# A change to a kernel

A Trainium2 kernel in raw Bass for eight cores. Each change is traced through the code before it is run; then its result is given, and at the end why.

## The inputs

From the reference program:

~~~python
kernel_name = 'mk_prb_d1_jaxref_2048_8f03e5'
def setup_inputs(seed: int = 0):
    np.random.seed(seed)
    _w = jnp.asarray
    def _L0_attn_setup():
        import jax, jax.numpy as jnp
        import numpy as np
        N_HEADS = 16
        D_HEAD = 128
        D_MODEL = 2048
        MAXLEN = 2048
        key = jax.random.key(seed)
        ks = jax.random.split(key, 9)
        b, t = (2, 2048)
        hd = N_HEADS * D_HEAD
        init = 0.02
        return {'x': jax.random.normal(ks[0], (b, t, D_MODEL), dtype=jnp.float32), 'Wq': jax.random.normal(ks[1], (D_MODEL, hd), dtype=jnp.float32) * init, 'bq': jnp.zeros((hd,), dtype=jnp.float32), 'Wk': jax.random.normal(ks[2], (D_MODEL, hd), dtype=jnp.float32) * init, 'bk': jnp.zeros((hd,), dtype=jnp.float32), 'Wv': jax.random.normal(ks[3], (D_MODEL, hd), dtype=jnp.float32) * init, 'bv': jnp.zeros((hd,), dtype=jnp.float32), 'Wo': jax.random.normal(ks[4], (hd, D_MODEL), dtype=jnp.float32) * init, 'bo': jnp.zeros((D_MODEL,), dtype=jnp.float32)}
    _L0_attn_in = _L0_attn_setup()
    def _L0_ffn_setup():
        import jax, jax.numpy as jnp
        import numpy as np
        GROUP_SIZE = 64
        def ternary_quant(w_fp32, g=GROUP_SIZE):
            w = w_fp32.astype(jnp.bfloat16)
            w_g = w.reshape(-1, g)
            scale = jnp.clip(jnp.mean(jnp.abs(w_g), axis=-1, keepdims=True), 1e-08, None)
            q = jnp.clip(jnp.round(w_g / scale), -1, 1)
            w_hat = (q * scale).reshape(w.shape)
            return w + jax.lax.stop_gradient(w_hat - w)
        def rms_norm(x):
            eps = jnp.finfo(x.dtype).eps.astype(jnp.float32)
            xf = x.astype(jnp.float32)
            inv = jax.lax.rsqrt(jnp.mean(xf * xf, axis=-1, keepdims=True) + eps)
            return (xf * inv).astype(x.dtype)
        key = jax.random.key(seed)
        k1, k2, k3 = jax.random.split(key, 3)
        B, S, D = (2, 2048, 2048)
        H = 4 * D
        x = jax.random.normal(k1, (B, S, D), dtype=jnp.float32).astype(jnp.bfloat16)
        w_gate_up = jax.random.normal(k2, (2 * H, D), dtype=jnp.float32) * 0.02
        w_proj = jax.random.normal(k3, (D, H), dtype=jnp.float32) * 0.02
        return {'x': x, 'w_gate_up': w_gate_up, 'w_proj': w_proj}
    _L0_ffn_in = _L0_ffn_setup()
    _d = {
        "L0_attn_x": _L0_attn_in["x"],
        "L0_attn_Wq": _L0_attn_in["Wq"],
        "L0_attn_bq": _L0_attn_in["bq"],
        "L0_attn_Wk": _L0_attn_in["Wk"],
        "L0_attn_bk": _L0_attn_in["bk"],
        "L0_attn_Wv": _L0_attn_in["Wv"],
        "L0_attn_bv": _L0_attn_in["bv"],
        "L0_attn_Wo": _L0_attn_in["Wo"],
        "L0_attn_bo": _L0_attn_in["bo"],
        "L0_ffn_w_gate_up": _L0_ffn_in["w_gate_up"],
        "L0_ffn_w_proj": _L0_ffn_in["w_proj"],
    }
    _x0 = _d["L0_attn_x"]
    _d["L0_attn_x"] = jax.random.normal(jax.random.fold_in(jax.random.key(seed), 1), (4, 2048, 2048), dtype=_x0.dtype)
    del _x0
    return _d
~~~

## The kernel

This version passes the check below. Parts that the changes do not touch are left out, as marked.

~~~python
import numpy as np
import ml_dtypes
import concourse.bass as bass
import concourse.mybir as mybir
from concourse.bass_utils import run_bass_kernel_spmd
BF = ml_dtypes.bfloat16
F32 = mybir.dt.float32
BF16 = mybir.dt.bfloat16
U32 = mybir.dt.uint32
AF = mybir.ActivationFunctionType
AL = mybir.AluOpType
AX = mybir.AxisListType
T = 2048
TQ = 1024
D = 2048
NH = 16
NC_ = 16
FFH = 8192
EPS_LN = 1e-5
EPS_RMS = float(np.finfo(np.float32).eps)
SCL = float(1.0 / np.float32(np.sqrt(np.float64(128))))
BIG = 1.0e30
NGU = 64
NDN = 32
NPR = NGU + NDN
HEAD4 = (("S", 0), ("S", 1), ("S", 2), ("F", 0), ("S", 3), ("S", 4), ("F", 1), ("B", 0),
         ("S", 5), ("F", 2), ("S", 6), ("S", 7), ("A", 0), ("F", 3))
HEAD8 = (("S", 0), ("S", 1), ("F", 0), ("S", 2), ("S", 3), ("F", 1), ("F", 2), ("S", 4), ("F", 3),
         ("B", 0), ("S", 5), ("F", 4), ("S", 6), ("F", 5), ("S", 7), ("F", 6), ("A", 0), ("F", 7))
def pieces(i):
    n = 256 * (i + 1)
    return [n] if i < 4 else [1024, n - 1024]
PIECE0 = [0, 1, 2, 3, 4, 6, 8, 10, 12]
def proj_units():
    units = []
    for b in range(16):
        units += [("V", 0, b), ("V", 1, b)]
    for cc in range(16):
        units += [("Q", cc, 0), ("Q", cc, 1)]
    units += [("K", 0, t) for t in range(4)]
    fills = []
    for h in range(NH):
        k = [("K", h + 1, t) for t in range(4)] if h + 1 < NH else []
        g = {1: 2, 2: 3}.get(h // 4)
        v = [("V", g, 4 * (h % 4) + t) for t in range(4)] if g else []
        f = [u for pair in zip(k, v) for u in pair] if k and v and h % 4 else k + v
        fills.append((len(units), f))
        units += f
    return units, fills
UNITS, FILLS = proj_units()
UNIT_AT = {u: n for n, u in enumerate(UNITS)}
def head_items(h):
    n = len(FILLS[h][1])
    return [x for x in (HEAD8 if n > 4 else HEAD4) if x[0] != "F" or x[1] < n]
def build_nc():
    nc = bass.Bass("TRN2", target_bir_lowering=False, dynamic_dma_scratch_size=8192)
    def din(name, shape, dt=F32):
        return nc.dram_tensor(name, shape, dt, kind="ExternalInput").ap()
# ... lines 59 to 62 left out
    wv_d = din("wv_p", [4, 128, 16 * 512])
    wo_d = din("wo_p", [16, 128, D])
    wf_d = din("wf_p", [NPR, 128, 4096])
    bias_d = din("bias_p", [128, 64])
    mask_d = din("mask_p", [128, 256])
    on4_d = din("on4", [128, 128], BF16)
    out_d = nc.dram_tensor("out", [16, 128, TQ], F32, kind="ExternalOutput").ap()
    acc_d = nc.dram_tensor("accd", [16, 128, TQ], F32, kind="Internal").ap()
    SB = nc.SBUF_PARTITION_SIZE_BYTES
    BASE = 8192 + 512
    KB = 1024
    def at(name, cols, dt, o):
        n = cols * (2 if dt == BF16 else 4)
        assert o >= BASE and o + n <= SB, (name, o, n)
        return nc.alloc_sbuf_tensor_at(name, [128, cols], dt, offset=o)
    o = BASE
    bias = at("bias", 64, F32, o); o += 256
    mask = at("mask", 256, F32, o); o += KB
    on4 = at("on4s", 128, BF16, o); o += 256
    onf = at("onf", 128, F32, o); o += 512
    bqs = at("bqs", 16, F32, o); o += 64
    st = [at("st%d" % i, 24, F32, o + 128 * i) for i in range(2)]; o += 256
    sm = [at("sm%d" % i, 8, F32, o + 32 * i) for i in range(4)]; o += 128
    C2 = o
    silu = [at("silu%d" % i, 512, F32, o + 2 * KB * i) for i in range(2)]; o += 4 * KB
    hsq = at("hsq", 512, F32, o); o += 2 * KB
    acc = at("acc", 1024, F32, o); o += 4 * KB
    gs = at("gs", 256, F32, o); o += KB
    ghi = at("ghi", 256, BF16, o); o += 512
    glo = at("glo", 256, BF16, o); o += 512
    sc = [at("sc%d" % i, 256, BF16, o + 512 * i) for i in range(2)]; o += KB
    RW = o
    w = [at("w%d" % i, 4096, BF16, RW + 8 * KB * i) for i in range(4)]
    a2 = at("a2", 4096, BF16, RW + 32 * KB)
    XO = RW + 40 * KB
    XT = [at("XT_own", 16 * TQ, BF16, XO)]
    HO = XO + 32 * KB
    assert HO + 128 * KB <= SB, (HO, SB)
    Hb = at("Hb", 64 * TQ, BF16, HO)
    V = [at("V%d" % i, 16 * 512, BF16, HO + 16 * KB * i) for i in range(2)]
    PTB = at("PTB", 16 * 512, BF16, HO + 32 * KB)
    WvB = at("WvB", 16 * 512, BF16, HO + 32 * KB)
    WvA = at("WvA", 16 * 512, BF16, HO + 48 * KB)
    XT.append(at("XT_oth", 16 * TQ, BF16, HO + 64 * KB))
    Qb = at("Qb", 16 * TQ, BF16, HO + 96 * KB)
    Xf = [at("Xf%d" % i, D, F32, HO + 96 * KB + 8 * KB * i) for i in range(3)]
    XN = [at("XN%d" % i, D, BF16, HO + 120 * KB + 4 * KB * i) for i in range(2)]
    KT = [at("KT%d" % i, T, BF16, C2 + 4 * KB * i) for i in range(2)]
    Ss = [at("Ss%d" % i, T, F32, RW + 8 * KB * i) for i in range(2)]
    Pb = [at("Pb%d" % i, T, BF16, RW + 16 * KB + 4 * KB * i) for i in range(2)]
    Wk = [at("Wk%d" % i, D, BF16, RW + 24 * KB + 4 * KB * i) for i in range(2)]
    PTA = at("PTA", 8 * 512, BF16, RW + 32 * KB)
    Wq = [at("Wq%d" % i, D, BF16, RW + 4 * KB * i) for i in range(6)]
# ... lines 116 to 121 left out
    PS = nc.alloc_psum_tensor("PS", [128, 4096], F32)
    def bank(n, lo=0, hi=512):
        return PS[:, n * 512 + lo:n * 512 + hi]
    names = ["cst", "misc", "dve", "x_ld0", "x_ld1", "x_ld2", "ln_var", "ln_std", "xn_done",
             "xt_st0", "xt_st1", "pu_mm", "pu_ev", "s_mm", "s_ev", "ex_done", "p_done",
             "pt_st0", "pt_st1", "pv_mm", "o_ev", "om_mm", "om_ev", "g_mm", "red", "hi_done",
             "lo_done", "sc_done", "abs_done", "qt_done", "pr_mm", "gu_mm", "silu_done", "h_done",
             "sq_done", "acc_done", "rms_mm", "rms_std", "inv_done", "dn_mm", "dn_ev",
             "wk_ld0", "wk_ld1", "wv2_ld", "wv3_ld"]
# ... lines 131 to 134 left out
    S = {n: nc.alloc_semaphore(n) for n in names}
    def w_stat(j, u, c):
        k = (u * 16 + c) * 128
        return w[j % 4][:, k:k + 128]
    def pe_unit(e, n):
        kind, a, b = UNITS[n]
        bk = 4 + n % 2
        if n >= 2:
            e.wait_ge(S["pu_ev"], n - 1)
        if kind == "V":
            if a < 2:
                e.wait_ge(S["xt_st%d" % (b % 2)], 16 * (b // 2 + 1))
            else:
                e.wait_ge(S["wv%d_ld" % a], 16)
            wv = WvB if a == 1 else WvA
            xt = XT[b % 2]
            for c in range(16):
                if a < 2 and b == 0 and c % 4 == 0:
                    e.wait_ge(S["wv%s_ld%d" % ("AB"[a], c // 4)], 16)
                ii = e.matmul(bank(bk), xt[:, c * TQ + (b // 2) * 128:c * TQ + (b // 2) * 128 + 128],
                              wv[:, c * 512:(c + 1) * 512], start=(c == 0), stop=(c == 15))
        elif kind == "Q":
            if b == 0:
                e.wait_ge(S["wq_ld%d" % (a % 6)], 16 * (a // 6 + 1))
            for c in range(16):
                mov = XT[b][:, c * TQ:(c + 1) * TQ].rearrange("p (k s) -> p k s", s=128)[:, :, 0:64]
                ii = e.matmul(bank(bk), Wq[a % 6][:, c * 128:(c + 1) * 128], mov,
                              start=(c == 0), stop=(c == 15))
        else:
            if b == 0:
                e.wait_ge(S["wk_ld%d" % (a % 2)], 16 * (a // 2 + 1))
            xt = XT[b // 2]
            for c in range(16):
                k = c * TQ + (b % 2) * 512
                ii = e.matmul(bank(bk), Wk[a % 2][:, c * 128:(c + 1) * 128], xt[:, k:k + 512],
                              start=(c == 0), stop=(c == 15))
        ii.then_inc(S["pu_mm"], 1)
    def pe_logits(e, h, i):
        kt = KT[h % 2]
        q = Qb[:, h * TQ + i * 128:h * TQ + i * 128 + 128]
        if i == 0:
            e.wait_ge(S["pu_ev"], UNIT_AT[("K", h, 3)] + 1)
        col = 0
        for k, n in enumerate(pieces(i)):
            m = 12 * h + PIECE0[i] + k
            if m >= 2:
                e.wait_ge(S["s_ev"], m - 1)
            for lo in range(0, n, 512):
                wd = min(512, n - lo)
                ii = e.matmul(bank(2 * (m % 2) + lo // 512, 0, wd), q,
                              kt[:, col:col + wd], start=True, stop=True)
                col += wd
            ii.then_inc(S["s_mm"], 1)
    def pe_pv(e, h, half):
        g = h // 4
        n = 4 * h + 2 * (half + 1)
        e.wait_ge(S["pu_ev"], UNIT_AT[("V", g, 15)] + 1)
        e.wait_ge(S["pt_st0"], 16 * n)
        e.wait_ge(S["pt_st1"], 16 * n)
        if h:
            e.wait_ge(S["o_ev"], 2 * h - 1 + half)
        last = 7 if half == 0 else 15
        pt = PTB if half else PTA
        for j in range(last + 1):
            i0 = max(0, j // 2 - 4 * half)
            ii = e.matmul(bank(6 + half, i0 * 128, 512),
                          V[g % 2][:, j * 512 + (h % 4) * 128:j * 512 + (h % 4) * 128 + 128],
                          pt[:, j * 512 + i0 * 128:(j + 1) * 512],
                          start=(j == 0), stop=(j == last))
        ii.then_inc(S["pv_mm"], 1)
    def pe_gsum(e, j):
        e.wait_ge(S["hi_done"], j + 1)
        if j >= 2:
            e.wait_ge(S["sc_done"], j - 1)
        e.matmul(bank(6 + j % 2, 0, 256), on4[:, :], ghi[:, :], start=True, stop=False)
        e.wait_ge(S["lo_done"], j + 1)
        e.matmul(bank(6 + j % 2, 0, 256), on4[:, :], glo[:, :], start=False,
                 stop=True).then_inc(S["g_mm"], 1)
    def pe_oproj(e, dd, half, h0, h1):
        for h in range(h0, h1):
            ii = e.matmul(bank(2 * (dd % 3) + half), Wo[dd % 3][:, h * 128:(h + 1) * 128],
                          Qb[:, h * TQ + half * 512:h * TQ + half * 512 + 512],
                          start=(h == 0), stop=(h == 15))
        return ii
    def pe_prog(e):
        for n in range(FILLS[0][0]):
            pe_unit(e, n)
        for h in range(NH):
            for kind, i in head_items(h):
                if kind == "S":
                    pe_logits(e, h, i)
                elif kind == "F":
                    pe_unit(e, FILLS[h][0] + i)
                elif kind == "A":
                    pe_pv(e, h, 0)
                elif h:
                    pe_pv(e, h - 1, 1)
        e.wait_ge(S["o_ev"], 30)
        e.wait_ge(S["pu_ev"], len(UNITS))
        for dd in (2, 0, 1):
            e.wait_ge(S["wo_ld%d" % dd], 16)
            if dd == 0:
                e.wait_ge(S["s_ev"], 12 * NH)
            for half in range(2):
                pe_oproj(e, dd, half, 0, 15)
        pe_pv(e, 15, 1)
        e.wait_ge(S["o_ev"], 32)
        for dd in range(16):
            if dd >= 3:
                e.wait_ge(S["wo_ld%d" % (dd % 3)], 16 * (dd // 3 + 1))
                e.wait_ge(S["om_ev"], 2 * (dd - 3) + 2)
            for half in range(2):
                pe_oproj(e, dd, half, 15 if dd < 3 else 0, 16).then_inc(S["om_mm"], 1)
            if dd == 8:
                pe_gsum(e, 0)
# ... lines 250 to 295 left out
    def act_unit(e, n):
        kind, a, b = UNITS[n]
        bk = 4 + n % 2
        e.wait_ge(S["pu_mm"], n + 1)
        if kind == "V":
            if a >= 2 and b == 0:
                e.wait_ge(S["pv_mm"], 8 * (a - 1))
            ii = e.activation(V[a % 2][:, b * 512:(b + 1) * 512], bank(bk), AF.Copy)
        elif kind == "Q":
            dst = Qb[:, :].rearrange("p (h i c r) -> p h i c r", h=16, i=8, c=16)[:, b::2, :, a, :]
            src = bank(bk).rearrange("p (k r i) -> p k i r", k=8, r=8)
            ii = e.activation(dst, src, AF.Identity, bias=bqs[:, a:a + 1], scale=-SCL)
        else:
            dst = KT[a % 2][:, :].rearrange("p (k s x) -> p k s x", s=2, x=128)
            dst = dst[:, 4 * (b % 2):4 * (b % 2) + 4, b // 2, :]
            src = bank(bk).rearrange("p (k x) -> p k x", x=128)
            ii = e.activation(dst, src, AF.Identity, bias=bias[:, 16 + a:17 + a])
        ii.then_inc(S["pu_ev"], 1)
    def act_std(e, b):
        e.wait_ge(S["ln_var"], b + 1)
        e.activation(sm[b % 2][:, 3:4], sm[b % 2][:, 2:3], AF.Sqrt).then_inc(S["ln_std"], 1)
    def act_exp(e, n):
        h, i = n // 8, n % 8
        nk = 256 * (i + 1)
        e.wait_ge(S["s_ev"], 12 * h + PIECE0[i + 1])
        e.activation(Ss[n % 2][:, 0:nk], Ss[n % 2][:, 0:nk], AF.Exp, bias=sm[n % 2][:, 4:5],
                     scale=-1.0, accum_out=sm[n % 2][:, 5:6]).then_inc(S["ex_done"], 1)
    def act_o(e, h, half):
        e.wait_ge(S["pv_mm"], 2 * h + half + 1)
        e.activation(Qb[:, h * TQ + half * 512:h * TQ + half * 512 + 512], bank(6 + half),
                     AF.Identity, bias=bias[:, 32 + h:33 + h]).then_inc(S["o_ev"], 1)
    def act_abs(e, j):
        e.wait_ge(S["w_ld%d" % (j % 4)], 16 * (j // 4 + 1))
        if j:
            e.wait_ge(S["qt_done"], j)
        e.activation(a2[:, :], w[j % 4][:, :], AF.Abs, scale=2.0).then_inc(S["abs_done"], 1)
    def act_hi(e, j):
        e.wait_ge(S["red"], j + 1)
        if j:
            e.wait_ge(S["g_mm"], j)
        e.activation(ghi[:, :], gs[:, :], AF.Copy).then_inc(S["hi_done"], 1)
    def act_silu(e, n):
        bk = 2 * ((n + 1) % 3)
        e.wait_ge(S["gu_mm"], n + 1)
        if n >= 2:
            e.wait_ge(S["h_done"], n - 1)
        e.activation(silu[n % 2][:, :], bank(bk), AF.Silu).then_inc(S["silu_done"], 1)
    def act_sq(e, n):
        j, half = n // 2, n % 2
# ... lines 345 to 347 left out
        e.activation(hsq[:, :], Hb[:, j * TQ + half * 512:j * TQ + half * 512 + 512],
                     AF.Square).then_inc(S["sq_done"], 1)
    def act_prog(e):
        e.wait_ge(S["cst"], 48)
        e.activation(bqs[:, :], bias[:, 0:16], AF.Copy, scale=-SCL).then_inc(S["misc"], 1)
        e.wait_ge(S["misc"], 1)
        for b in range(4):
            act_std(e, b)
        for b in range(16):
            act_unit(e, 2 * b)
            act_unit(e, 2 * b + 1)
            if b + 4 < 16:
                act_std(e, b + 4)
        for n in range(32, FILLS[0][0]):
            act_unit(e, n)
        for h in range(NH):
            for kind, i in head_items(h):
                if kind == "S":
                    act_exp(e, 8 * h + i)
                elif kind == "F":
                    act_unit(e, FILLS[h][0] + i)
                elif kind == "A":
                    act_o(e, h, 0)
                elif h:
                    act_o(e, h - 1, 1)
        act_o(e, 15, 1)
        act_abs(e, 0)
        act_hi(e, 0)
        act_abs(e, 1)
        act_hi(e, 1)
        for j in range(NGU):
            if j:
                act_silu(e, 2 * j - 1)
            act_hi(e, j + 2)
            if j:
                act_sq(e, 2 * j - 1)
            act_silu(e, 2 * j)
            act_abs(e, j + 2)
            act_sq(e, 2 * j)
        act_silu(e, 2 * NGU - 1)
        act_hi(e, NGU + 2)
        act_sq(e, 2 * NGU - 1)
        act_abs(e, NGU + 2)
        e.wait_ge(S["rms_mm"], 1)
        e.wait_ge(S["dve"], dve_at["eps"])
        for half in range(2):
            ii = e.activation(inv[:, half * 512:(half + 1) * 512], bank(half), AF.Sqrt,
                              bias=sm[2][:, 0:1], scale=1.0 / FFH)
        ii.then_inc(S["rms_std"], 1)
        for j in range(NGU + 3, NPR):
            act_hi(e, j)
            act_abs(e, j)
    chain = [0]
    dve_at = {}
    def own(e, ii):
        ii.then_inc(S["dve"], 1)
        chain[0] += 1
        e.wait_ge(S["dve"], chain[0])
    def dve_ln(e, b):
        xf, s, m = Xf[b % 3], st[b % 2], sm[b % 2]
        e.wait_ge(S["x_ld%d" % (b % 3)], 16 * (b // 3 + 1))
        for k in range(4):
            ii = e.bn_stats(s[:, 6 * k:6 * k + 6], xf[:, k * 512:(k + 1) * 512])
        own(e, ii)
        if b >= 2:
            e.wait_ge(S["xn_done"], b - 1)
        own(e, e.bn_aggr(m[:, 0:2], s[:, :]))
        e.tensor_scalar(m[:, 2:3], m[:, 1:2], EPS_LN, None, AL.add).then_inc(S["ln_var"], 1)
        e.wait_ge(S["ln_std"], b + 1)
        own(e, e.reciprocal(m[:, 6:7], m[:, 3:4]))
        if b >= 2:
            e.wait_ge(S["xt_st%d" % (b % 2)], 16 * (b // 2))
        e.tensor_scalar(XN[b % 2][:, :], xf[:, :], m[:, 0:1], m[:, 6:7], AL.subtract,
                        AL.mult).then_inc(S["xn_done"], 1)
    def dve_evict(e, n):
        h, i = n // 8, n % 8
        s, m = Ss[n % 2], sm[n % 2]
        nk = 256 * (i + 1)
        ps = pieces(i)
        p0 = 12 * h + PIECE0[i]
        start = BIG
        col = 0
        if n >= 2:
            e.wait_ge(S["p_done"], n - 1)
        for k, c in enumerate(ps):
            src = 1024 * ((p0 + k) % 2)
            e.wait_ge(S["s_mm"], p0 + k + 1)
            lastp = k == len(ps) - 1
            c0 = c - 256 if lastp else c
            if lastp:
                ii = e.tensor_tensor(s[:, nk - 256:nk], PS[:, src + c0:src + c], mask[:, :],
                                     AL.add)
            if c0:
                ii = e.tensor_scalar(s[:, col:col + c0], PS[:, src:src + c0], 1.0, start,
                                     AL.mult, AL.min, accum_out=m[:, 6 + k:7 + k])
                start = m[:, 6 + k:7 + k]
            if lastp:
                own(e, ii)
                e.tensor_scalar(s[:, nk - 256:nk], s[:, nk - 256:nk], 1.0, start, AL.mult,
                                AL.min, accum_out=m[:, 4:5]).then_inc(S["s_ev"], 1)
            else:
                ii.then_inc(S["s_ev"], 1)
                e.wait_ge(S["s_ev"], p0 + k + 1)
            col += c
    def dve_norm(e, n):
        nk = 256 * (n % 8 + 1)
        m = sm[n % 2]
        e.wait_ge(S["ex_done"], n + 1)
        own(e, e.reciprocal(m[:, 3:4], m[:, 5:6]))
        if n >= 2:
            e.wait_ge(S["pt_st%d" % (n % 2)], 16 * (n // 2))
        e.tensor_scalar(Pb[n % 2][:, 0:nk], Ss[n % 2][:, 0:nk], m[:, 3:4], None,
                        AL.mult).then_inc(S["p_done"], 1)
    def dve_red(e, j):
        e.wait_ge(S["w_ld%d" % (j % 4)], 16 * (j // 4 + 1))
        if j:
            e.wait_ge(S["lo_done"], j)
            e.wait_ge(S["hi_done"], j)
        e.tensor_reduce(gs[:, :].rearrange("p (u m) -> p u m", u=2),
                        w[j % 4][:, :].rearrange("p (u c m) -> p u m c", u=2, c=16),
                        AX.X, AL.add, apply_absolute_value=True).then_inc(S["red"], 1)
    def dve_scale(e, j):
        e.wait_ge(S["g_mm"], j + 1)
# ... lines 471 to 490 left out
        j, half = n // 2, n % 2
        bk = 2 * ((n + 1) % 3)
# ... lines 493 to 499 left out
        half = n % 2
# ... lines 501 to 504 left out
    def dve_om(e, dd):
        for half in range(2):
            hs = slice(half * 512, (half + 1) * 512)
            e.wait_ge(S["om_mm"], 2 * dd + half + 1)
            if half == 0:
                e.wait_ge(S["xr_ld%d" % (dd % 2)], 16 * (dd // 2 + 1))
                if dd >= 2:
                    e.wait_ge(S["ev_st%d" % (dd % 2)], 16 * (dd // 2))
            e.scalar_tensor_tensor(ev[dd % 2][:, hs], bank(2 * (dd % 3) + half),
                                   bias[:, 48 + dd:49 + dd], xr[dd % 2][:, hs],
                                   AL.add, AL.add).then_inc(S["om_ev"], 1)
    def dve_out(e, dd):
        for half in range(2):
# ... lines 518 to 526 left out
            e.tensor_tensor(ost[dd % 3][:, hs], ost[dd % 3][:, hs], act_[dd % 3][:, hs],
                            AL.add).then_inc(S["dn_ev"], 1)
    def dve_prog(e):
        e.memset(onf[:, :], 1.0)
        own(e, e.memset(sm[2][:, 0:1], EPS_RMS))
        dve_at["eps"] = chain[0]
        e.wait_ge(S["cst"], 48)
        for b in range(16):
            dve_ln(e, b)
        for h in range(NH):
            for kind, i in head_items(h):
                if kind == "S":
                    n = 8 * h + i
                    dve_evict(e, n)
                    if n:
                        dve_norm(e, n - 1)
        dve_norm(e, 127)
        for dd in range(16):
            dve_om(e, dd)
            if dd == 4:
                e.memset(acc[:, :], 0.0).then_inc(S["acc_done"], 1)
                dve_red(e, 0)
            if dd == 8:
                dve_scale(e, 0)
                dve_quant(e, 0)
            if dd == 10:
                dve_red(e, 1)
            if dd == 13:
                dve_scale(e, 1)
        for j in range(NPR):
            if j + 2 < NPR:
                dve_red(e, j + 2)
            if 0 < j <= NGU:
                dve_h(e, 2 * j - 1)
            if j + 1 < NPR:
                dve_quant(e, j + 1)
            if 0 < j <= NGU:
                dve_acc(e, 2 * j - 1)
            if j + 2 < NPR:
                dve_scale(e, j + 2)
            if j < NGU:
                dve_h(e, 2 * j)
                dve_acc(e, 2 * j)
            if j == NGU:
                e.wait_ge(S["rms_std"], 1)
                e.reciprocal(inv[:, :], inv[:, :]).then_inc(S["inv_done"], 1)
            if j > NGU and (j - NGU) % 2 == 0:
                dve_out(e, (j - NGU) // 2 - 1)
        dve_out(e, 15)
    def pool_wk(e, h):
        if h >= 2:
            e.wait_ge(S["pu_mm"], UNIT_AT[("K", h - 2, 3)] + 1)
        e.dma_start(out=Wk[h % 2][:, :], in_=wk_d[h]).then_inc(S["wk_ld%d" % (h % 2)], 16)
    def pool_w(e, j):
        if j >= 4:
            e.wait_ge(S["gu_mm"] if j - 4 < NGU else S["dn_mm"],
                      2 * (j - 4) + 2 if j - 4 < NGU else j - 4 - NGU + 1)
        e.dma_start(out=w[j % 4][:, :].rearrange("p (u n) -> p u n", u=2),
                    in_=wf_d[j].rearrange("p (u n) -> p u n", u=2)).then_inc(
            S["w_ld%d" % (j % 4)], 16)
# ... lines 587 to 591 left out
    def pool_wv(e, tile, g, q, sem):
        e.dma_start(out=tile[:, q * 2048:(q + 1) * 2048],
                    in_=wv_d[g][:, q * 2048:(q + 1) * 2048]).then_inc(S[sem], 16)
    def pool_prog(e):
        for q in range(4):
            pool_wv(e, WvA, 0, q, "wvA_ld%d" % q)
        for q in range(4):
            pool_wv(e, WvB, 1, q, "wvB_ld%d" % q)
        for cc in range(16):
            if cc >= 6:
                e.wait_ge(S["pu_mm"], UNIT_AT[("Q", cc - 6, 1)] + 1)
            e.dma_start(out=Wq[cc % 6][:, :], in_=wq_d[cc]).then_inc(S["wq_ld%d" % (cc % 6)], 16)
        pool_wk(e, 0)
        pool_wk(e, 1)
        for h in range(NH):
            if h == 1:
                e.dma_start(out=WvA[:, :].rearrange("p (u n) -> p u n", u=4),
                            in_=wv_d[2].rearrange("p (u n) -> p u n", u=4)).then_inc(
                    S["wv2_ld"], 16)
            if h == 7:
                e.wait_ge(S["pu_mm"], UNIT_AT[("V", 2, 15)] + 1)
                e.dma_start(out=WvA[:, :].rearrange("p (u n) -> p u n", u=4),
                            in_=wv_d[3].rearrange("p (u n) -> p u n", u=4)).then_inc(
                    S["wv3_ld"], 16)
            if h + 2 < NH:
                pool_wk(e, h + 2)
        e.wait_ge(S["pu_mm"], len(UNITS))
        for dd in range(3):
            e.dma_start(out=Wo[dd][:, :], in_=wo_d[dd]).then_inc(S["wo_ld%d" % dd], 16)
        e.wait_ge(S["p_done"], 128)
        pool_w(e, 0)
        pool_w(e, 1)
        e.wait_ge(S["pt_st0"], 16 * 64)
        e.wait_ge(S["pt_st1"], 16 * 64)
        for dd in range(3, 16):
            e.wait_ge(S["om_mm"], 2 * (dd - 3) + 2)
            e.dma_start(out=Wo[dd % 3][:, :], in_=wo_d[dd]).then_inc(S["wo_ld%d" % (dd % 3)], 16)
            if dd == 8:
# ... lines 630 to 639 left out
    def sp_prog(e):
        e.dma_start(out=bias[:, :], in_=bias_d).then_inc(S["cst"], 16)
        e.dma_start(out=mask[:, :], in_=mask_d).then_inc(S["cst"], 16)
        e.dma_start(out=on4[:, :], in_=on4_d).then_inc(S["cst"], 16)
        for b in range(3):
            e.dma_start(out=Xf[b][:, :], in_=x_d[b]).then_inc(S["x_ld%d" % b], 16)
        for b in range(16):
# ... lines 647 to 652 left out
        for n in range(128):
            h, i = n // 8, n % 8
            half, k = i // 4, i % 4
            nb = 2 * (i + 1)
            e.wait_ge(S["p_done"], n + 1)
            if h and k == 0:
                e.wait_ge(S["pv_mm"], 2 * h - 1 + half)
            pt = (PTB if half else PTA)[:, :].rearrange("p (j q) -> p j q", q=512)
            e.dma_start(out=pt[:, 0:nb, k * 128:(k + 1) * 128], in_=Pb[n % 2][:, 0:nb * 128],
                        transpose=True).then_inc(S["pt_st%d" % (n % 2)], 16)
            if n == 124:
                e.wait_ge(S["pu_mm"], len(UNITS))
                for dd in range(2):
                    e.dma_start(out=xr[dd][:, :], in_=xt_d[dd]).then_inc(S["xr_ld%d" % dd], 16)
        for dd in range(16):
            e.wait_ge(S["om_ev"], 2 * dd + 2)
            e.dma_start(out=acc_d[dd], in_=ev[dd % 2][:, :]).then_inc(S["ev_st%d" % (dd % 2)], 16)
            if dd + 2 < 16:
# ... lines 671 to 688 left out
        def _(v):
            dve_prog(v)
        @block.tensor
        def _(t):
            pe_prog(t)
        @block.scalar
        def _(s):
            act_prog(s)
        @block.gpsimd
        def _(g):
            pool_prog(g)
        @block.sync
        def _(sy):
            sp_prog(sy)
    return nc
def offsets(half):
    c = np.arange(16).reshape(2, 8)
    c = c[::-1] if half else c
    return (16 * np.arange(8)[None, None, :] + c[:, :, None]).reshape(-1)
def host_prep(inputs):
    x = np.asarray(inputs["L0_attn_x"], np.float32)
    def rows(m):
        return np.asarray(m, np.float32).reshape(128, 16, -1)
    def tiles(m, order):
        t = m.reshape(128, 16, -1, 128)[:, :, order, :]
        return np.ascontiguousarray(t.transpose(2, 0, 1, 3)).reshape(len(order), 128, -1)
# ... lines 715 to 724 left out
    wf = np.concatenate([g, p], axis=0)
    bq = np.asarray(inputs["L0_attn_bq"], np.float32).reshape(16, 128)
    bk = np.asarray(inputs["L0_attn_bk"], np.float32).reshape(16, 128)
    bv = np.asarray(inputs["L0_attn_bv"], np.float32).reshape(16, 128)
    bo = np.asarray(inputs["L0_attn_bo"], np.float32).reshape(16, 128)
    on4 = np.kron(np.eye(32), np.ones((4, 4))).astype(BF)
    shared = {}
    for half in range(2):
# ... lines 733 to 735 left out
        later = off[None, :] > off[:, None]
        mask = np.zeros((128, 256), np.float32)
# ... lines 738 to 740 left out
        own = np.concatenate([128 * (2 * i + half) + off for i in range(8)])
        blocks = np.concatenate([128 * h + off for h in heads])
        shared[half] = ({
            "wq_p": tiles(wq, chunks), "wk_p": tiles(wk, heads),
            "wv_p": np.ascontiguousarray(v).reshape(4, 128, -1),
            "wo_p": np.ascontiguousarray(wo[heads].transpose(2, 1, 0, 3)).reshape(16, 128, -1),
            "wf_p": wf, "mask_p": mask, "on4": on4,
            "bias_p": np.ascontiguousarray(
                np.concatenate([bq[chunks], bk[heads], bv[heads], bo], axis=0).T),
        }, own, blocks)
    maps, owns = [], []
    for core in range(8):
        b, half = core // 2, core % 2
        m, own, blocks = shared[half]
# ... lines 755 to 770 left out
~~~

## The check

Each version is built for the chip and then run in the instruction-level simulator with its race detector on. The run must end, and the outputs must be finite and agree with the reference within bounds. A version can fail by a data race, a semaphore race, a deadlock, NaN or inf, wrong values, a read of memory that it has not written, or a refusal by the build. The simulator fills memory that was never written with NaN and refuses most reads of bytes that still belong to an earlier tile.

## Change 1, to the kernel above

~~~diff
--- before.py
+++ after.py
@@ -23,10 +23,7 @@
 NGU = 64
 NDN = 32
 NPR = NGU + NDN
-HEAD4 = (("S", 0), ("S", 1), ("S", 2), ("F", 0), ("S", 3), ("S", 4), ("F", 1), ("B", 0),
-         ("S", 5), ("F", 2), ("S", 6), ("S", 7), ("A", 0), ("F", 3))
-HEAD8 = (("S", 0), ("S", 1), ("F", 0), ("S", 2), ("S", 3), ("F", 1), ("F", 2), ("S", 4), ("F", 3),
-         ("B", 0), ("S", 5), ("F", 4), ("S", 6), ("F", 5), ("S", 7), ("F", 6), ("A", 0), ("F", 7))
+VFILL = (3, 3, 3, 3, 2, 2, 2, 3, 3, 3, 3, 2, 0, 0, 0, 0)
 def pieces(i):
     n = 256 * (i + 1)
     return [n] if i < 4 else [1024, n - 1024]
@@ -38,20 +35,35 @@
     for cc in range(16):
         units += [("Q", cc, 0), ("Q", cc, 1)]
     units += [("K", 0, t) for t in range(4)]
+    later = [("V", g, t) for g in (2, 3) for t in range(16)]
     fills = []
     for h in range(NH):
         k = [("K", h + 1, t) for t in range(4)] if h + 1 < NH else []
-        g = {1: 2, 2: 3}.get(h // 4)
-        v = [("V", g, 4 * (h % 4) + t) for t in range(4)] if g else []
-        f = [u for pair in zip(k, v) for u in pair] if k and v and h % 4 else k + v
+        v, later = later[:VFILL[h]], later[VFILL[h]:]
+        f = [u for pair in zip(k, v) for u in pair] + k[len(v):]
+        if h == 6:
+            f = k + v
         fills.append((len(units), f))
         units += f
     return units, fills
 UNITS, FILLS = proj_units()
 UNIT_AT = {u: n for n, u in enumerate(UNITS)}
 def head_items(h):
-    n = len(FILLS[h][1])
-    return [x for x in (HEAD8 if n > 4 else HEAD4) if x[0] != "F" or x[1] < n]
+    spread = [("F", u, x) for u in range(len(FILLS[h][1])) for x in range(2)]
+    slots = [("S", i, k) for i in range(8) for k in range(len(pieces(i)))]
+    cost = [pieces(i)[k] + 400 for _, i, k in slots]
+    out, done, put = [], 0, 0
+    for n, item in enumerate(slots):
+        out.append(item)
+        done += cost[n]
+        if n in (5, 6) and h:
+            out.append(("B", n - 5, 0))
+        while put < len(spread) * done // sum(cost):
+            out.append(spread[put])
+            put += 1
+        if n == 9:
+            out.append(("A", 0, 0))
+    return out
 def build_nc():
     nc = bass.Bass("TRN2", target_bir_lowering=False, dynamic_dma_scratch_size=8192)
     def din(name, shape, dt=F32):
@@ -64,7 +76,8 @@
     wo_d = din("wo_p", [16, 128, D])
     wf_d = din("wf_p", [NPR, 128, 4096])
     bias_d = din("bias_p", [128, 64])
-    mask_d = din("mask_p", [128, 256])
+    mask_d = din("mask_p", [128, 256], BF16)
+    ident_d = din("ident", [128, 128], BF16)
     on4_d = din("on4", [128, 128], BF16)
     out_d = nc.dram_tensor("out", [16, 128, TQ], F32, kind="ExternalOutput").ap()
     acc_d = nc.dram_tensor("accd", [16, 128, TQ], F32, kind="Internal").ap()
@@ -77,12 +90,13 @@
         return nc.alloc_sbuf_tensor_at(name, [128, cols], dt, offset=o)
     o = BASE
     bias = at("bias", 64, F32, o); o += 256
-    mask = at("mask", 256, F32, o); o += KB
+    mask = at("mask", 256, BF16, o); o += 512
+    ident = at("ident_s", 128, BF16, o); o += 256
     on4 = at("on4s", 128, BF16, o); o += 256
     onf = at("onf", 128, F32, o); o += 512
     bqs = at("bqs", 16, F32, o); o += 64
-    st = [at("st%d" % i, 24, F32, o + 128 * i) for i in range(2)]; o += 256
     sm = [at("sm%d" % i, 8, F32, o + 32 * i) for i in range(4)]; o += 128
+    eps = at("eps", 8, F32, o); o += 32
     C2 = o
     silu = [at("silu%d" % i, 512, F32, o + 2 * KB * i) for i in range(2)]; o += 4 * KB
     hsq = at("hsq", 512, F32, o); o += 2 * KB
@@ -91,7 +105,9 @@
     ghi = at("ghi", 256, BF16, o); o += 512
     glo = at("glo", 256, BF16, o); o += 512
     sc = [at("sc%d" % i, 256, BF16, o + 512 * i) for i in range(2)]; o += KB
+    o = max(o, C2 + 13 * KB + 512)
     RW = o
+    st = [at("st%d" % i, 24, F32, RW + 32 * KB + 128 * i) for i in range(2)]
     w = [at("w%d" % i, 4096, BF16, RW + 8 * KB * i) for i in range(4)]
     a2 = at("a2", 4096, BF16, RW + 32 * KB)
     XO = RW + 40 * KB
@@ -108,8 +124,9 @@
     Xf = [at("Xf%d" % i, D, F32, HO + 96 * KB + 8 * KB * i) for i in range(3)]
     XN = [at("XN%d" % i, D, BF16, HO + 120 * KB + 4 * KB * i) for i in range(2)]
     KT = [at("KT%d" % i, T, BF16, C2 + 4 * KB * i) for i in range(2)]
-    Ss = [at("Ss%d" % i, T, F32, RW + 8 * KB * i) for i in range(2)]
-    Pb = [at("Pb%d" % i, T, BF16, RW + 16 * KB + 4 * KB * i) for i in range(2)]
+    V.append(at("V2", 16 * 512, BF16, RW))
+    Pb = [at("P%d" % i, 1280 + 256 * i, BF16,
+             [C2 + 8 * KB, C2 + 10 * KB + 512, RW + 16 * KB, RW + 20 * KB][i]) for i in range(4)]
     Wk = [at("Wk%d" % i, D, BF16, RW + 24 * KB + 4 * KB * i) for i in range(2)]
     PTA = at("PTA", 8 * 512, BF16, RW + 32 * KB)
     Wq = [at("Wq%d" % i, D, BF16, RW + 4 * KB * i) for i in range(6)]
@@ -123,8 +140,8 @@
     def bank(n, lo=0, hi=512):
         return PS[:, n * 512 + lo:n * 512 + hi]
     names = ["cst", "misc", "dve", "x_ld0", "x_ld1", "x_ld2", "ln_var", "ln_std", "xn_done",
-             "xt_st0", "xt_st1", "pu_mm", "pu_ev", "s_mm", "s_ev", "ex_done", "p_done",
-             "pt_st0", "pt_st1", "pv_mm", "o_ev", "om_mm", "om_ev", "g_mm", "red", "hi_done",
+             "xt_st0", "xt_st1", "pu_mm", "pu_ev", "s_mm", "mx_done", "ex_done", "p_done",
+             "pt_st0", "pt_st1", "pt_st2", "pt_st3", "pv_mm", "o_ev", "om_mm", "om_ev", "g_mm", "red", "hi_done",
              "lo_done", "sc_done", "abs_done", "qt_done", "pr_mm", "gu_mm", "silu_done", "h_done",
              "sq_done", "acc_done", "rms_mm", "rms_std", "inv_done", "dn_mm", "dn_ev",
              "wk_ld0", "wk_ld1", "wv2_ld", "wv3_ld"]
@@ -136,19 +153,19 @@
     def w_stat(j, u, c):
         k = (u * 16 + c) * 128
         return w[j % 4][:, k:k + 128]
-    def pe_unit(e, n):
+    def pe_unit(e, n, c0, c1):
         kind, a, b = UNITS[n]
         bk = 4 + n % 2
-        if n >= 2:
+        if c0 == 0 and n >= 2:
             e.wait_ge(S["pu_ev"], n - 1)
         if kind == "V":
             if a < 2:
                 e.wait_ge(S["xt_st%d" % (b % 2)], 16 * (b // 2 + 1))
-            else:
+            elif b == 0:
                 e.wait_ge(S["wv%d_ld" % a], 16)
             wv = WvB if a == 1 else WvA
             xt = XT[b % 2]
-            for c in range(16):
+            for c in range(c0, c1):
                 if a < 2 and b == 0 and c % 4 == 0:
                     e.wait_ge(S["wv%s_ld%d" % ("AB"[a], c // 4)], 16)
                 ii = e.matmul(bank(bk), xt[:, c * TQ + (b // 2) * 128:c * TQ + (b // 2) * 128 + 128],
@@ -156,52 +173,59 @@
         elif kind == "Q":
             if b == 0:
                 e.wait_ge(S["wq_ld%d" % (a % 6)], 16 * (a // 6 + 1))
-            for c in range(16):
+            for c in range(c0, c1):
                 mov = XT[b][:, c * TQ:(c + 1) * TQ].rearrange("p (k s) -> p k s", s=128)[:, :, 0:64]
                 ii = e.matmul(bank(bk), Wq[a % 6][:, c * 128:(c + 1) * 128], mov,
                               start=(c == 0), stop=(c == 15))
         else:
-            if b == 0:
+            if b == 0 and c0 == 0:
                 e.wait_ge(S["wk_ld%d" % (a % 2)], 16 * (a // 2 + 1))
             xt = XT[b // 2]
-            for c in range(16):
+            for c in range(c0, c1):
                 k = c * TQ + (b % 2) * 512
                 ii = e.matmul(bank(bk), Wk[a % 2][:, c * 128:(c + 1) * 128], xt[:, k:k + 512],
                               start=(c == 0), stop=(c == 15))
-        ii.then_inc(S["pu_mm"], 1)
-    def pe_logits(e, h, i):
+        if c1 == 16:
+            ii.then_inc(S["pu_mm"], 1)
+    def pe_logits(e, h, i, k):
         kt = KT[h % 2]
         q = Qb[:, h * TQ + i * 128:h * TQ + i * 128 + 128]
         if i == 0:
             e.wait_ge(S["pu_ev"], UNIT_AT[("K", h, 3)] + 1)
-        col = 0
-        for k, n in enumerate(pieces(i)):
-            m = 12 * h + PIECE0[i] + k
-            if m >= 2:
-                e.wait_ge(S["s_ev"], m - 1)
-            for lo in range(0, n, 512):
-                wd = min(512, n - lo)
-                ii = e.matmul(bank(2 * (m % 2) + lo // 512, 0, wd), q,
-                              kt[:, col:col + wd], start=True, stop=True)
-                col += wd
-            ii.then_inc(S["s_mm"], 1)
-    def pe_pv(e, h, half):
+        m = 12 * h + PIECE0[i] + k
+        b0 = 2 * (m % 2)
+        n = pieces(i)[k]
+        last = k == len(pieces(i)) - 1
+        if m >= 2:
+            e.wait_ge(S["ex_done"], m - 1)
+        for lo in range(0, n, 512):
+            wd = min(512, n - lo)
+            ii = e.matmul(bank(b0 + lo // 512, 0, wd), q,
+                          kt[:, 1024 * k + lo:1024 * k + lo + wd], start=True,
+                          stop=not (last and lo + wd == n))
+        if last:
+            lo = n - 256
+            ii = e.matmul(bank(b0 + lo // 512, lo % 512, lo % 512 + 256), ident[:, :], mask[:, :],
+                          start=False, stop=True)
+        ii.then_inc(S["s_mm"], 1)
+    def pe_pv(e, h, half, j0, j1):
         g = h // 4
-        n = 4 * h + 2 * (half + 1)
-        e.wait_ge(S["pu_ev"], UNIT_AT[("V", g, 15)] + 1)
-        e.wait_ge(S["pt_st0"], 16 * n)
-        e.wait_ge(S["pt_st1"], 16 * n)
-        if h:
-            e.wait_ge(S["o_ev"], 2 * h - 1 + half)
         last = 7 if half == 0 else 15
+        if j0 == 0:
+            e.wait_ge(S["pu_ev"], UNIT_AT[("V", g, 15)] + 1)
+            for x in range(4):
+                e.wait_ge(S["pt_st%d" % x], 16 * (2 * h + half + 1))
+            if h:
+                e.wait_ge(S["o_ev"], 2 * h - 1 + half)
         pt = PTB if half else PTA
-        for j in range(last + 1):
+        for j in range(j0, j1):
             i0 = max(0, j // 2 - 4 * half)
             ii = e.matmul(bank(6 + half, i0 * 128, 512),
-                          V[g % 2][:, j * 512 + (h % 4) * 128:j * 512 + (h % 4) * 128 + 128],
+                          V[g % 3][:, j * 512 + (h % 4) * 128:j * 512 + (h % 4) * 128 + 128],
                           pt[:, j * 512 + i0 * 128:(j + 1) * 512],
                           start=(j == 0), stop=(j == last))
-        ii.then_inc(S["pv_mm"], 1)
+        if j1 == last + 1:
+            ii.then_inc(S["pv_mm"], 1)
     def pe_gsum(e, j):
         e.wait_ge(S["hi_done"], j + 1)
         if j >= 2:
@@ -218,26 +242,26 @@
         return ii
     def pe_prog(e):
         for n in range(FILLS[0][0]):
-            pe_unit(e, n)
+            pe_unit(e, n, 0, 16)
         for h in range(NH):
-            for kind, i in head_items(h):
+            for kind, i, k in head_items(h):
                 if kind == "S":
-                    pe_logits(e, h, i)
+                    pe_logits(e, h, i, k)
                 elif kind == "F":
-                    pe_unit(e, FILLS[h][0] + i)
+                    pe_unit(e, FILLS[h][0] + i, 8 * k, 8 * k + 8)
                 elif kind == "A":
-                    pe_pv(e, h, 0)
-                elif h:
-                    pe_pv(e, h - 1, 1)
+                    pe_pv(e, h, 0, 0, 8)
+                else:
+                    pe_pv(e, h - 1, 1, 8 * i, 8 * i + 8)
         e.wait_ge(S["o_ev"], 30)
         e.wait_ge(S["pu_ev"], len(UNITS))
         for dd in (2, 0, 1):
             e.wait_ge(S["wo_ld%d" % dd], 16)
             if dd == 0:
-                e.wait_ge(S["s_ev"], 12 * NH)
+                e.wait_ge(S["ex_done"], 12 * NH)
             for half in range(2):
                 pe_oproj(e, dd, half, 0, 15)
-        pe_pv(e, 15, 1)
+        pe_pv(e, 15, 1, 0, 16)
         e.wait_ge(S["o_ev"], 32)
         for dd in range(16):
             if dd >= 3:
@@ -298,9 +322,9 @@
         bk = 4 + n % 2
         e.wait_ge(S["pu_mm"], n + 1)
         if kind == "V":
-            if a >= 2 and b == 0:
-                e.wait_ge(S["pv_mm"], 8 * (a - 1))
-            ii = e.activation(V[a % 2][:, b * 512:(b + 1) * 512], bank(bk), AF.Copy)
+            if a == 3 and b == 0:
+                e.wait_ge(S["pv_mm"], 8)
+            ii = e.activation(V[a % 3][:, b * 512:(b + 1) * 512], bank(bk), AF.Copy)
         elif kind == "Q":
             dst = Qb[:, :].rearrange("p (h i c r) -> p h i c r", h=16, i=8, c=16)[:, b::2, :, a, :]
             src = bank(bk).rearrange("p (k r i) -> p k i r", k=8, r=8)
@@ -314,12 +338,19 @@
     def act_std(e, b):
         e.wait_ge(S["ln_var"], b + 1)
         e.activation(sm[b % 2][:, 3:4], sm[b % 2][:, 2:3], AF.Sqrt).then_inc(S["ln_std"], 1)
-    def act_exp(e, n):
-        h, i = n // 8, n % 8
-        nk = 256 * (i + 1)
-        e.wait_ge(S["s_ev"], 12 * h + PIECE0[i + 1])
-        e.activation(Ss[n % 2][:, 0:nk], Ss[n % 2][:, 0:nk], AF.Exp, bias=sm[n % 2][:, 4:5],
-                     scale=-1.0, accum_out=sm[n % 2][:, 5:6]).then_inc(S["ex_done"], 1)
+    def act_exp(e, h, i, k):
+        n = 8 * h + i
+        p = 12 * h + PIECE0[i] + k
+        c, m = pieces(i)[k], sm[n % 4]
+        if k == 0 and n >= 4:
+            e.wait_ge(S["pt_st%d" % (n % 4)], 16 * (n // 4))
+        e.wait_ge(S["mx_done"], p + 1)
+        if k:
+            e.activation(m[:, 5:6], m[:, 0:1], AF.Exp, bias=m[:, 2:3], scale=-1.0)
+        e.activation(Pb[n % 4][:, 1024 * k:1024 * k + c],
+                     PS[:, 1024 * (p % 2):1024 * (p % 2) + c], AF.Exp,
+                     bias=m[:, 2 * k:2 * k + 1], scale=-1.0,
+                     accum_out=m[:, 3 + k:4 + k]).then_inc(S["ex_done"], 1)
     def act_o(e, h, half):
         e.wait_ge(S["pv_mm"], 2 * h + half + 1)
         e.activation(Qb[:, h * TQ + half * 512:h * TQ + half * 512 + 512], bank(6 + half),
@@ -348,7 +379,7 @@
         e.activation(hsq[:, :], Hb[:, j * TQ + half * 512:j * TQ + half * 512 + 512],
                      AF.Square).then_inc(S["sq_done"], 1)
     def act_prog(e):
-        e.wait_ge(S["cst"], 48)
+        e.wait_ge(S["cst"], 64)
         e.activation(bqs[:, :], bias[:, 0:16], AF.Copy, scale=-SCL).then_inc(S["misc"], 1)
         e.wait_ge(S["misc"], 1)
         for b in range(4):
@@ -361,14 +392,15 @@
         for n in range(32, FILLS[0][0]):
             act_unit(e, n)
         for h in range(NH):
-            for kind, i in head_items(h):
+            for kind, i, k in head_items(h):
                 if kind == "S":
-                    act_exp(e, 8 * h + i)
+                    act_exp(e, h, i, k)
                 elif kind == "F":
-                    act_unit(e, FILLS[h][0] + i)
+                    if k:
+                        act_unit(e, FILLS[h][0] + i)
                 elif kind == "A":
                     act_o(e, h, 0)
-                elif h:
+                elif i:
                     act_o(e, h - 1, 1)
         act_o(e, 15, 1)
         act_abs(e, 0)
@@ -392,7 +424,7 @@
         e.wait_ge(S["dve"], dve_at["eps"])
         for half in range(2):
             ii = e.activation(inv[:, half * 512:(half + 1) * 512], bank(half), AF.Sqrt,
-                              bias=sm[2][:, 0:1], scale=1.0 / FFH)
+                              bias=eps[:, 0:1], scale=1.0 / FFH)
         ii.then_inc(S["rms_std"], 1)
         for j in range(NGU + 3, NPR):
             act_hi(e, j)
@@ -419,45 +451,35 @@
             e.wait_ge(S["xt_st%d" % (b % 2)], 16 * (b // 2))
         e.tensor_scalar(XN[b % 2][:, :], xf[:, :], m[:, 0:1], m[:, 6:7], AL.subtract,
                         AL.mult).then_inc(S["xn_done"], 1)
-    def dve_evict(e, n):
+    def dve_min(e, h, i, k):
+        n = 8 * h + i
+        p = 12 * h + PIECE0[i] + k
+        m = sm[n % 4]
+        if k == 0 and n >= 4:
+            e.wait_ge(S["p_done"], n - 3)
+        e.wait_ge(S["s_mm"], p + 1)
+        ii = e.tensor_reduce(m[:, k:k + 1], PS[:, 1024 * (p % 2):1024 * (p % 2) + pieces(i)[k]],
+                             AX.X, AL.min)
+        if k:
+            own(e, ii)
+            ii = e.tensor_tensor(m[:, 2:3], m[:, 0:1], m[:, 1:2], AL.min)
+        ii.then_inc(S["mx_done"], 1)
+    def dve_norm(e, n):
         h, i = n // 8, n % 8
-        s, m = Ss[n % 2], sm[n % 2]
-        nk = 256 * (i + 1)
-        ps = pieces(i)
-        p0 = 12 * h + PIECE0[i]
-        start = BIG
-        col = 0
-        if n >= 2:
-            e.wait_ge(S["p_done"], n - 1)
-        for k, c in enumerate(ps):
-            src = 1024 * ((p0 + k) % 2)
-            e.wait_ge(S["s_mm"], p0 + k + 1)
-            lastp = k == len(ps) - 1
-            c0 = c - 256 if lastp else c
-            if lastp:
-                ii = e.tensor_tensor(s[:, nk - 256:nk], PS[:, src + c0:src + c], mask[:, :],
-                                     AL.add)
-            if c0:
-                ii = e.tensor_scalar(s[:, col:col + c0], PS[:, src:src + c0], 1.0, start,
-                                     AL.mult, AL.min, accum_out=m[:, 6 + k:7 + k])
-                start = m[:, 6 + k:7 + k]
-            if lastp:
-                own(e, ii)
-                e.tensor_scalar(s[:, nk - 256:nk], s[:, nk - 256:nk], 1.0, start, AL.mult,
-                                AL.min, accum_out=m[:, 4:5]).then_inc(S["s_ev"], 1)
-            else:
-                ii.then_inc(S["s_ev"], 1)
-                e.wait_ge(S["s_ev"], p0 + k + 1)
-            col += c
-    def dve_norm(e, n):
-        nk = 256 * (n % 8 + 1)
-        m = sm[n % 2]
-        e.wait_ge(S["ex_done"], n + 1)
-        own(e, e.reciprocal(m[:, 3:4], m[:, 5:6]))
-        if n >= 2:
-            e.wait_ge(S["pt_st%d" % (n % 2)], 16 * (n // 2))
-        e.tensor_scalar(Pb[n % 2][:, 0:nk], Ss[n % 2][:, 0:nk], m[:, 3:4], None,
-                        AL.mult).then_inc(S["p_done"], 1)
+        nk, m, pb = 256 * (i + 1), sm[n % 4], Pb[n % 4]
+        e.wait_ge(S["ex_done"], 12 * h + PIECE0[i + 1])
+        if i < 4:
+            own(e, e.reciprocal(m[:, 7:8], m[:, 3:4]))
+            e.tensor_scalar(pb[:, 0:nk], pb[:, 0:nk], m[:, 7:8], None, AL.mult).then_inc(
+                S["p_done"], 1)
+        else:
+            own(e, e.scalar_tensor_tensor(m[:, 6:7], m[:, 3:4], m[:, 5:6], m[:, 4:5], AL.mult,
+                                          AL.add))
+            own(e, e.reciprocal(m[:, 7:8], m[:, 6:7]))
+            own(e, e.tensor_tensor(m[:, 1:2], m[:, 7:8], m[:, 5:6], AL.mult))
+            e.tensor_scalar(pb[:, 1024:nk], pb[:, 1024:nk], m[:, 7:8], None, AL.mult)
+            e.tensor_scalar(pb[:, 0:1024], pb[:, 0:1024], m[:, 1:2], None, AL.mult).then_inc(
+                S["p_done"], 1)
     def dve_red(e, j):
         e.wait_ge(S["w_ld%d" % (j % 4)], 16 * (j // 4 + 1))
         if j:
@@ -528,18 +550,17 @@
                             AL.add).then_inc(S["dn_ev"], 1)
     def dve_prog(e):
         e.memset(onf[:, :], 1.0)
-        own(e, e.memset(sm[2][:, 0:1], EPS_RMS))
+        own(e, e.memset(eps[:, 0:1], EPS_RMS))
         dve_at["eps"] = chain[0]
-        e.wait_ge(S["cst"], 48)
+        e.wait_ge(S["cst"], 64)
         for b in range(16):
             dve_ln(e, b)
         for h in range(NH):
-            for kind, i in head_items(h):
+            for kind, i, k in head_items(h):
                 if kind == "S":
-                    n = 8 * h + i
-                    dve_evict(e, n)
-                    if n:
-                        dve_norm(e, n - 1)
+                    dve_min(e, h, i, k)
+                    if k == 0 and (h or i):
+                        dve_norm(e, 8 * h + i - 1)
         dve_norm(e, 127)
         for dd in range(16):
             dve_om(e, dd)
@@ -598,17 +619,18 @@
         for q in range(4):
             pool_wv(e, WvB, 1, q, "wvB_ld%d" % q)
         for cc in range(16):
+            if cc == 10:
+                e.wait_ge(S["pu_mm"], 32)
+                e.dma_start(out=WvA[:, :].rearrange("p (u n) -> p u n", u=4),
+                            in_=wv_d[2].rearrange("p (u n) -> p u n", u=4)).then_inc(
+                    S["wv2_ld"], 16)
             if cc >= 6:
                 e.wait_ge(S["pu_mm"], UNIT_AT[("Q", cc - 6, 1)] + 1)
             e.dma_start(out=Wq[cc % 6][:, :], in_=wq_d[cc]).then_inc(S["wq_ld%d" % (cc % 6)], 16)
         pool_wk(e, 0)
         pool_wk(e, 1)
         for h in range(NH):
-            if h == 1:
-                e.dma_start(out=WvA[:, :].rearrange("p (u n) -> p u n", u=4),
-                            in_=wv_d[2].rearrange("p (u n) -> p u n", u=4)).then_inc(
-                    S["wv2_ld"], 16)
-            if h == 7:
+            if h == 6:
                 e.wait_ge(S["pu_mm"], UNIT_AT[("V", 2, 15)] + 1)
                 e.dma_start(out=WvA[:, :].rearrange("p (u n) -> p u n", u=4),
                             in_=wv_d[3].rearrange("p (u n) -> p u n", u=4)).then_inc(
@@ -621,8 +643,8 @@
         e.wait_ge(S["p_done"], 128)
         pool_w(e, 0)
         pool_w(e, 1)
-        e.wait_ge(S["pt_st0"], 16 * 64)
-        e.wait_ge(S["pt_st1"], 16 * 64)
+        for x in range(4):
+            e.wait_ge(S["pt_st%d" % x], 16 * 32)
         for dd in range(3, 16):
             e.wait_ge(S["om_mm"], 2 * (dd - 3) + 2)
             e.dma_start(out=Wo[dd % 3][:, :], in_=wo_d[dd]).then_inc(S["wo_ld%d" % (dd % 3)], 16)
@@ -640,6 +662,7 @@
     def sp_prog(e):
         e.dma_start(out=bias[:, :], in_=bias_d).then_inc(S["cst"], 16)
         e.dma_start(out=mask[:, :], in_=mask_d).then_inc(S["cst"], 16)
+        e.dma_start(out=ident[:, :], in_=ident_d).then_inc(S["cst"], 16)
         e.dma_start(out=on4[:, :], in_=on4_d).then_inc(S["cst"], 16)
         for b in range(3):
             e.dma_start(out=Xf[b][:, :], in_=x_d[b]).then_inc(S["x_ld%d" % b], 16)
@@ -658,8 +681,8 @@
             if h and k == 0:
                 e.wait_ge(S["pv_mm"], 2 * h - 1 + half)
             pt = (PTB if half else PTA)[:, :].rearrange("p (j q) -> p j q", q=512)
-            e.dma_start(out=pt[:, 0:nb, k * 128:(k + 1) * 128], in_=Pb[n % 2][:, 0:nb * 128],
-                        transpose=True).then_inc(S["pt_st%d" % (n % 2)], 16)
+            e.dma_start(out=pt[:, 0:nb, k * 128:(k + 1) * 128], in_=Pb[n % 4][:, 0:nb * 128],
+                        transpose=True).then_inc(S["pt_st%d" % (n % 4)], 16)
             if n == 124:
                 e.wait_ge(S["pu_mm"], len(UNITS))
                 for dd in range(2):
@@ -744,7 +767,8 @@
             "wq_p": tiles(wq, chunks), "wk_p": tiles(wk, heads),
             "wv_p": np.ascontiguousarray(v).reshape(4, 128, -1),
             "wo_p": np.ascontiguousarray(wo[heads].transpose(2, 1, 0, 3)).reshape(16, 128, -1),
-            "wf_p": wf, "mask_p": mask, "on4": on4,
+            "wf_p": wf, "mask_p": mask.astype(BF), "ident": np.eye(128).astype(BF),
+            "on4": on4,
             "bias_p": np.ascontiguousarray(
                 np.concatenate([bq[chunks], bk[heads], bv[heads], bo], axis=0).T),
         }, own, blocks)
~~~

### Trace

1. The diff in order.
   - `VFILL` and `proj_units` re-spread V groups 2 and 3 over heads. `head_items` now gives triples, with fills and B in halves.
   - `mask` becomes BF16; `ident` and `eps` are new; `st` moves to RW+32K; RW gets a floor.
   - `Ss` goes. `V2` sits at RW. Four `Pb` replace two.
   - `s_ev` goes; `mx_done`, `pt_st2` and `pt_st3` arrive.
   - PE: split units, the mask added by a matmul, split pv.
   - ACT: exp straight from PSUM. DVE: `dve_min` and a new `dve_norm`.
   - Pool: wv2 load at cc 10, wv3 load at h 6. SP: one more constant load, `pt_st%4`. Host: `ident`, bf16 mask.

2. Space. Constants were 256+1024+256+512+64+256+128 = 2496 bytes. Now they are 256+512+256+256+512+64+128+32 = 2016. The block from C2 was 13312 and is floored at 13824. RW = 8704+2016+13824 = 24544, and HO+128K = 24544+204800 = 229344, against 229312 before. The Trainium skill's SBUF page gives 224 KiB, 229376 bytes, per partition: 32 to spare. C2 = 10720 and RW are multiples of 32, as are the Pb offsets, so the DMA transpose's alignment holds.

3. Do the Pb tiles hold their rows? Slot x serves i = x and x+4, so at most 256(x+5) = 1280+256x columns, exactly the allocation. P0 spans C2+8K to 10.5K, P1 to 13.5K = RW, P2 RW+16K to 19.5K, P3 RW+20K to 24K. KT ends at C2+8K, Wk starts at RW+24K. Disjoint.

4. Schedule. `VFILL` sums to 32: group 2 ends in head 5 (12+2+2), group 3 runs heads 6 to 11. The slots are 12: i=0..3 at 0..3, then i=4 at 4,5 up to i=7 at 10,11. At slot 11 `done` equals the sum, so every fill is put, each unit's halves in order. PE, ACT and DVE walk the same list; ACT takes a unit at k=1 and the B output at i=1.

5. Logit PSUM. i=0: n=256, `start=True` on columns 0..256, then the mask with `start=False` on the same ones. i=2: n=768, the second piece fills bank b0+1 columns 0..256, and lo=512 puts the mask there. i=3: lo=768, bank b0+1 columns 256..512, already written by that bank's matmul. i=7: pieces 1024 and 1024, only the second masked. All accumulations hit freshly written columns. `ident.T @ mask` returns mask; the zeros times a bf16 1e30-sized value stay zero, assuming the unseen mask lines still use finite BIG.

6. Could PE overwrite a bank still being read? Piece m waits `ex_done >= m-1`, so the exp of m-2 is done. That exp followed `mx_done`, raised after the DVE reduce. One increment per piece on each, 12 per head. DVE and ACT work on one bank pair only in turn. This closes for m=2, m=12h and m=191; the o-projection waits 192 before banks 0 to 3.

7. Softmax arithmetic. Logits are negated, so min is the right statistic. Piece 0 uses bias m0; piece 1 uses m2=min(m0,m1). ACT forms m5 = exp(m2-m0). `dve_norm` forms m3*m5+m4, inverts it to m7, scales piece 1 by m7 and piece 0 by m1 = m7*m5. Consistent. For i<4 only m3 and m7 are used.

8. Same-engine visibility on DVE. m1's reduce passes through `own` before the tensor_tensor; m0 came from an earlier DVE instruction, behind that wait too. Each scalar in `dve_norm` goes through `own`. m5 is an ACT result whose instruction precedes the exp that raises `ex_done`; ACT is a strict FIFO per the Trainium skill's PSUM page, and the increment is engine-attached. The DVE's wait covers it.

9. Reuse of sm and Pb. `dve_min` for n>=4 waits `p_done >= n-3`, hence norm n-4. ACT writes Pb[n%4] only after `pt_st[n%4] >= 16*(n//4)`, the transpose of n-4: n=4 needs 16, n=127 needs 16*31 = 496. Only one transpose per semaphore is ever in flight, so no other increment can fill the count. All transposes issue from SP, one stream.

10. Can the waits circle? B(h-1) in head h needs transposes to 8h-1; norm 8h-1 follows dve_min(8h,0), slot 0, earlier. Transpose 8h+4 needs pv_mm 2h, which is B(h-1), after slot 6. Its first consumer is exp of 8h+8, next head. A(h) needs transposes to 8h+3, whose norm follows slot 4. Slots 6 to 9 need only transposes to 8h+2. No cycle.

11. V buffers. V2 overlays Wq[0..3]; its first writer is ACT on ("V",2,0) after `pu_mm`, past all Q matmuls, which complete in program order. Group 3 goes to V[0] and waits `pv_mm >= 8`, heads 0 to 3 finished. Later w[0], w[1] overwrite V2 after `p_done >= 128`; the last V2 read, B(11), precedes logits of head 12 in the PE queue, so it is done.

12. WvA. wv2's load waits `pu_mm >= 32`, all V 0 and 1 units. wv3's waits UNIT_AT[("V",2,15)]+1, in head 5, and is wanted after four K units of head 6. Wk 7 went out at h=5, Wk 8 follows. Neither load waits on what it feeds.

13. P0 and P1 against the later tiles: acc covers C2+6K..10K, gs, ghi, glo and sc to 13K. Could the memset at dd==4 strike bytes transpose 124 still reads? `dve_om` first waits `om_mm`; the PE raises it after `pe_pv(15,1)`, which waits all four pt_st at 16*32 = 512. Ordered.

14. Constants and smaller moves. `cst` totals 64 over four loads and ACT and DVE wait 64; PE reads mask and ident only after `pu_ev`, raised by ACT after that wait. `st` lies under PTA, but LN precedes the first transpose. `eps` is private, written by DVE and awaited via dve_at. Operands are SBUF or a single PSUM input, legal for DVE and ACT.

15. Split units and pv. Open groups sit in banks 4/5 and 6/7, away from the logits, and `start` appears only at c==0 or j==0. The semaphore fires only at c1==16 or last+1. Waits at c0==0 or j0==0 come before the second half in the queue.

16. Weighing: no fault survives. The riskiest new access is the Pb overlay on acc and gs, closed by the pt_st waits inside `pe_pv`; the tight space leaves 32 bytes. Left-out tails of pool_prog, sp_prog and host_prep are not judged. The forecast is a pass.

Verdict before the run: it passes the check (chance of passing: 88 in 100).

### Result

The version passed the check. It also gave the right result on a Trainium2 chip.

## Why change 1 passed

A near version deadlocked:

~~~text
DeadlockException: Deadlock detected!
simulate(): machine quiescent with 5 timeline(s) still parked — deadlock:
  Core 0: PE waits for PL, PL waits for PE.
  Core 0: PE is stuck at I-6226 (EventSemaphore, just before kernel.py:186): wk_ld0 (Sem143) is 48 and must be >= 64. PL I-17882 (DMACopy, kernel.py:600) would add 16, but comes 3 instructions after I-17879, where PL is stuck; 4 more instructions would add to it.
  Core 0: PL is stuck at I-17879 (EventSemaphore, just before kernel.py:635): pu_mm (Sem111) is 102 and must be >= 106. PE I-6246 (Matmult, kernel.py:186) would add 1, but comes 20 instructions after I-6226, where PE is stuck; 57 more instructions would add to it.
[cut]
~~~

From that version to this one:

~~~diff
--- before.py
+++ after.py
@@ -631,5 +631,5 @@
         pool_wk(e, 1)
         for h in range(NH):
-            if h == 4:
+            if h == 6:
                 e.wait_ge(S["pu_mm"], UNIT_AT[("V", 2, 15)] + 1)
                 e.dma_start(out=WvA[:, :].rearrange("p (u n) -> p u n", u=4),
~~~

One place that can break is the Pool queue, where the wait before the group 3 load into `WvA` (`wv3_ld`) also holds every later `Wk` load.

`VFILL` puts 68 units first, then 7, 7, 7, 7 and 6, so head 5's fills start at unit 102, `("K", 6, 0)`. `("V", 2, 15)` is unit 105, so Pool waits for `pu_mm` 106.

Unit 102 needs the fourth load on `wk_ld0`, `16 * (6 // 2 + 1)` = 64. That load is `pool_wk(e, h + 2)` at h = 4.

With `if h == 6:`, the loads of `Wk` 6 and 7 (at h = 4 and 5) precede the wait. PE can then finish units 102 to 105, and the wait clears. Head 7 is the first to need `Wk` 8, queued behind it.

The near version has `if h == 4:`, so the wait stands before the load of `Wk` 6. Its message shows that circle: PE holds at `wk_ld0` 48 of 64, while Pool holds at `pu_mm` 102 of 106, three instructions before the I-17882 load.

The deciding rule comes from the code and the message: a wait holds everything behind it on its queue, so it must not need work that a later load on that queue feeds.

The trace in hindsight. The forecast was right. Step 12 is nearest to the deciding point: it places the wv3 wait in head 5 and `Wk` 7 at h = 5, ahead of it. It does not say that head 5 itself needs `Wk` 6 before `("V", 2, 15)`, and step 10's search for cycles leaves Pool out.

Step 11 is false in "B(11), precedes logits of head 12 in the PE queue". `head_items` puts its halves after slots 5 and 6 of head 12, so slots 0 to 5 come first. The overwrite is still ordered, since `p_done` 128 needs later logits.

The pass settles step 5's assumption about the unseen mask lines for these inputs, and that step 2's layout fits. Step 5 slips in naming a "second piece" for i=2: `pieces(2)` is the one piece `[768]`, and what fills bank b0+1 is that piece's second matmul, at lo=512; its columns are right. Step 16 leaves the unprinted tails unjudged.

To carry over. When a change moves work to other heads and moves a blocking wait on a load queue, find the unit that satisfies the wait and check that every load needed up to that unit is issued earlier on that queue.
